# A change to a kernel

A Trainium2 kernel in raw Bass. Each change is traced through the code before it is run; then its result is given, and at the end why.

## The inputs

From the reference program:

~~~python
kernel_name = 'mk_macaron_d4_jaxref_r8_46a4c3'
~~~

The reference program's inputs, by name, type and shape:

~~~text
L0_attn_x: float32 [2, 1024, 128]
L0_attn_log_A: float32 [128]
L0_attn_B_w: float32 [128, 128]
L0_attn_B_b: float32 [128]
L0_attn_C_w: float32 [128, 128]
L0_attn_C_b: float32 [128]
L0_ffn_cn_w1: float32 [128, 128]
L0_ffn_cn_b1: float32 [128]
L0_ffn_cn_w2: float32 [128, 64]
L0_ffn_cn_b2: float32 [64]
L0_ffn_cn_w3: float32 [64, 32]
L0_ffn_cn_b3: float32 [32]
L0_ffn_cn_w4: float32 [32, 1]
L0_ffn_cn_b4: float32 [1]
L0_ffn_gc_w1: float32 [128, 64]
L0_ffn_gc_b1: float32 [64]
L0_ffn_gc_w2: float32 [64, 32]
L0_ffn_gc_b2: float32 [32]
L0_ffn_gc_w3: float32 [32, 1]
L0_ffn_gc_b3: float32 [1]
L0_ffn_adaptive_range: float32 [1]
L1_attn_Wq: float32 [128, 128]
L1_attn_bq: float32 [128]
L1_attn_Wk: float32 [128, 128]
L1_attn_bk: float32 [128]
L1_attn_Wv: float32 [128, 128]
L1_attn_bv: float32 [128]
L1_attn_Wo: float32 [128, 128]
L1_attn_bo: float32 [128]
L1_ffn_router_w: float32 [128, 8]
L1_ffn_up_w: float32 [7, 128, 512]
L1_ffn_gate_w: float32 [7, 128, 512]
L1_ffn_down_w: float32 [7, 512, 128]
L1_ffn_shared_up_w: float32 [128, 512]
L1_ffn_shared_gate_w: float32 [128, 512]
L1_ffn_shared_down_w: float32 [512, 128]
L2_attn_norm_w: float32 [128]
L2_attn_norm_b: float32 [128]
L2_attn_qkv_w: float32 [384, 128]
L2_attn_qkv_b: float32 [384]
L2_attn_proj_w: float32 [128, 128]
L2_attn_proj_b: float32 [128]
L2_ffn_w1_w: float32 [512, 128]
L2_ffn_w1_s: float32 [512]
L2_ffn_w2_w: float32 [512, 128]
L2_ffn_w2_s: float32 [512]
L2_ffn_h1_w: float32 [512, 512]
L2_ffn_h1_s: float32 [512]
L2_ffn_h2_w: float32 [512, 512]
L2_ffn_h2_s: float32 [512]
L2_ffn_w3_w: float32 [128, 512]
L2_ffn_w3_s: float32 [128]
L3_attn_norm1_w: float32 [128]
L3_attn_norm2_w: float32 [128]
L3_attn_g_wq: float32 [128, 128]
L3_attn_g_kv_down: float32 [128, 32]
L3_attn_g_k_up: float32 [32, 32]
L3_attn_g_v_up: float32 [32, 32]
L3_attn_g_wo: float32 [128, 128]
L3_attn_l_wq: float32 [128, 128]
L3_attn_l_wk: float32 [128, 32]
L3_attn_l_wv: float32 [128, 32]
L3_attn_l_wo: float32 [128, 128]
L3_ffn_Wg: float32 [128, 32]
L3_ffn_W1: float32 [32, 128, 64]
L3_ffn_W2: float32 [32, 64, 128]
L3_ffn_W3: float32 [32, 128, 64]
L3_ffn_Ws1: float32 [128, 128]
L3_ffn_Ws2: float32 [128, 128]
L3_ffn_Ws3: float32 [128, 128]
~~~

## The kernel

This version passes the check below. Parts that the changes do not touch are left out, as marked.

~~~python
from contextlib import ExitStack
import numpy as np
import concourse.bass as bass
from concourse import mybir
ALU = mybir.AluOpType
ACT = mybir.ActivationFunctionType
AX = mybir.AxisListType
F32 = mybir.dt.float32
BF16 = mybir.dt.bfloat16
U16 = mybir.dt.uint16
I32 = mybir.dt.int32
P = 128
D = 128
NB, T = 2, 1024
N = NB * T
NT = N // P
CH = 512
NC = N // CH
TPC = CH // P
LN_EPS = 1e-5
# ... lines 21 to 35 left out
L3_COLS, L3_W = columns([
# ... lines 37 to 41 left out
class Steps:
    def __init__(self, eng, sem):
        self.eng, self.sem, self.n = eng, sem, 0
    def did(self, ins):
        ins.then_inc(self.sem, 1)
        self.n += 1
        return self.n
    def after(self, n):
        self.eng.wait_ge(self.sem, n)
    def chain(self, ins):
        self.after(self.did(ins))
class Core:
    def __init__(self, nc, ctx):
        self.nc, self.ctx = nc, ctx
        self.stage_sems = []
        self.x = self.sb(ctx, "x", [P, NT, D])
        self.xn = self.sb(ctx, "xn", [P, NT, D])
        self.xnT = self.sb(ctx, "xnT", [P, N])
        self.stats = self.sb(ctx, "stats", [P, NT, 6])
        self.meanvar = self.sb(ctx, "meanvar", [P, NT, 2])
        self.rstd = self.sb(ctx, "rstd", [P, NT])
        self.zero = self.sb(ctx, "zero", [P, D])
        self.mhalf = self.sb(ctx, "mhalf", [P, NT])
        self.const = self.sb(ctx, "const", [P, CONST_W])
        self.psum = ctx.enter_context(nc.psum_tensor("psum", [P, 8, CH], F32))
    def sb(self, ctx, name, shape, dt=F32):
        return ctx.enter_context(self.nc.sbuf_tensor(name, shape, dt))
# ... lines 69 to 72 left out
    def sem(self, ctx, name):
        s = self.nc.alloc_semaphore(name, num=self.first_stage_sem + len(self.stage_sems))
        self.stage_sems.append(s)
        return s
# ... lines 77 to 84 left out
    def c(self, name):
        a, w = CONST_COLS[name]
        return self.const[:, a:a + w]
class LayerNorm:
    BANKS = (6, 7)
    def __init__(self, core, ctx, tag, x_in=None, banks=BANKS):
# ... lines 91 to 93 left out
        self.var_ready = core.sem(ctx, tag + "var_ready")
        self.eps_added = core.sem(ctx, tag + "eps_added")
        self.rstd_ready = core.sem(ctx, tag + "rstd_ready")
        self.stat_step = core.sem(ctx, tag + "stat_step")
        self.xn_ready = core.sem(ctx, tag + "xn_ready")
        self.turned = core.sem(ctx, tag + "turned")
        self.xnT_ready = core.sem(ctx, tag + "xnT_ready")
    def vector(self, v):
        k = self.k
        def statistics(c):
# ... lines 104 to 108 left out
            for t in tiles:
                v.wait_ge(self.stat_step, t + 1)
                ins = v.bn_aggr(k.meanvar[:, t, :], k.stats[:, t, :])
                ins.then_inc(self.var_ready, 1)
        def normalise(c):
            v.wait_ge(self.var_ready, TPC * (c + 1))
            v.wait_ge(self.rstd_ready, c + 1)
            for t in range(TPC * c, TPC * (c + 1)):
                v.tensor_scalar(k.xn[:, t, :], k.x[:, t, :], k.meanvar[:, t, 0:1], k.rstd[:, t:t + 1],
                                ALU.subtract, ALU.mult).then_inc(self.xn_ready, 1)
        statistics(0)
        for c in range(NC):
            if c + 1 < NC:
# ... lines 122 to 134 stand in the diff
            pe.wait_ge(self.xnT_ready, c - 1)
        for t in range(TPC):
            pe.wait_ge(self.xn_ready, TPC * c + t + 1)
            ins = pe.transpose(k.psum[:, self.banks[c % 2], t * P:(t + 1) * P], k.xn[:, TPC * c + t, :], k.c("ident"))
        ins.then_inc(self.turned, 1)
    def scalar(self, act, c):
        k = self.k
        act.wait_ge(self.turned, c + 1)
        act.activation(k.xnT[:, c * CH:(c + 1) * CH], k.psum[:, self.banks[c % 2], :], ACT.Copy).then_inc(self.xnT_ready, 1)
def first_loads(core, sp, dram, loads):
    def chunk(c):
        rows = dram["x"][c * CH:(c + 1) * CH, :].rearrange("(t p) d -> p t d", p=P)
        sp.dma_start(core.x[:, TPC * c:TPC * (c + 1), :], rows).then_inc(core.x_in[c], 16)
# ... lines 148 to 150 left out
    tile, name, sem = loads[0]
# ... lines 152 to 154 left out
def later_loads(core, sp, dram, loads, sorted_x, cleared):
    K = sorted_x.shape[0] // P
    for tile, name, sem in loads[1:]:
        sp.dma_start(tile, dram[name]).then_inc(sem, 16)
    sp.wait_ge(core.zero_set, 1)
    sp.dma_start(sorted_x.rearrange("(k p) d -> p k d", p=P), core.zero[:, :].unsqueeze(1).broadcast_to([P, K, D])).then_inc(cleared, 16)
def coupling_stage(core, w0, w0_in, tag, loading=None):
# ... lines 162 to 165 left out
    def w(name, rows=P):
        a, n = L0_COLS[name]
        return w0[0:rows, a:a + n]
    with ExitStack() as ctx:
        ln = LayerNorm(core, ctx, tag, core.x_in if loading else None)
# ... lines 171 to 180 left out
        slope = core.sb(ctx, tag + "slope", [P, 2])
# ... lines 182 to 185 left out
        dve_step = core.sem(ctx, tag + "dve_step")
# ... lines 187 to 195 left out
        block = core.block(ctx)
# ... lines 197 to 204 left out
        def _(g):
            if loading:
                g.memset(core.mhalf[:, :], -0.5).then_inc(core.mhalf_set, 1)
                g.wait_ge(core.mhalf_set, 1)
            ln.pool(g)
# ... lines 210 to 315 left out
def scan_stage(core, w0, tag):
    nc = core.nc
    CPB = T // CH
    def w(name, rows=P):
        a, n = L0_COLS[name]
        return w0[0:rows, a:a + n]
    with ExitStack() as ctx:
        ln = LayerNorm(core, ctx, tag)
# ... lines 324 to 329 left out
        dve_step = core.sem(ctx, tag + "dve_step")
# ... lines 331 to 334 left out
        block = core.block(ctx)
        @block.gpsimd
        def _(g):
            ln.pool(g)
        @block.scalar
        def _(act):
            act.activation(decay[:, :], w("log_A"), ACT.Sigmoid).then_inc(decay_ready, 1)
            for c in range(NC):
                ln.scalar(act, c)
                act.wait_ge(bx_pe, c + 1)
                act.activation(bx[:, c, :], core.psum[:, c, :], ACT.Identity, bias=w("B_b")).then_inc(bx_ready, 1)
# ... lines 346 to 380 left out
def top1_stage(core, w1, w1_in, dram_experts, sorted_x, sorted_y, cleared, scattered, gathered, call, tag):
    nc = core.nc
    E, HT = 8, 4
    H = HT * P
    GATE_AT, UP_AT, DOWN_AT = 0, H, 2 * H
    BLOCKS = (N + (E - 1) * (P - 1)) // P
# ... lines 387 to 392 left out
    with ExitStack() as ctx:
        ln = LayerNorm(core, ctx, tag)
        logit = core.sb(ctx, tag + "logit", [P, NT, E])
        prob = core.sb(ctx, tag + "prob", [P, NT, E])
        first = core.sb(ctx, tag + "first", [P, NT, E])
        chosen = core.sb(ctx, tag + "chosen", [P, E, NT])
        most = core.sb(ctx, tag + "most", [P, NT])
        total = core.sb(ctx, tag + "total", [P, NT])
# ... lines 401 to 410 left out
        table = core.sb(ctx, tag + "table", [P, BLOCKS], I32)
        experts = core.sb(ctx, tag + "experts", [P, E - 1, 3 * H])
        shared = core.sb(ctx, tag + "shared", [P, 3 * H])
        rows = [core.sb(ctx, f"{tag}rows{odd}", [P, D]) for odd in range(2)]
# ... lines 415 to 422 left out
        dve_step = core.sem(ctx, tag + "dve_step")
# ... lines 424 to 428 left out
        table_ready = core.sem(ctx, tag + "table_ready")
# ... lines 430 to 442 left out
        spilled = core.sem(ctx, tag + "spilled")
        block = core.block(ctx)
# ... lines 445 to 544 left out
            def turn(pair, odd):
                pe.wait_ge(rows_in[odd], pair * 16 + 16)
                reach(pe, rowsT_ready, pair * 2 + odd)
                pe.transpose(core.psum[:, TURN, 0:P], rows[odd][:, :], core.c("ident")).then_inc(turn_pe, 1)
# ... lines 549 to 596 left out
        def _(v):
# ... lines 598 to 660 left out
            def turned(k, odd):
# ... lines 662 to 664 left out
            def step(pair, odd, parts):
# ... lines 666 to 670 left out
                if 2 in parts:
                    v.wait_ge(down_pe, k + DOWN0 - 1)
                    dst = outs[:, bass.ds(k - 2, 1), :].rearrange("p o d -> p (o d)")
# ... lines 674 to 681 left out
def mlp_stage(core, w2, w2_in, tag):
    nc = core.nc
    HT = 4
    def w(name, j=0):
        a, n = L2_COLS[name]
        return w2[:, a + j * P:a + (j + 1) * P] if n > HT else w2[:, a + j:a + j + 1]
    with ExitStack() as ctx:
        ln = LayerNorm(core, ctx, tag)
# ... lines 690 to 703 left out
        block = core.block(ctx)
# ... lines 705 to 707 left out
        def _(g):
            ln.pool(g)
# ... lines 710 to 728 left out
        def _(pe):
# ... lines 730 to 745 left out
            with pe.Fori(0, NC) as c:
                for layer, name in ((0, "h1T"), (1, "h2T")):
                    for j in range(HT):
# ... lines 749 to 752 left out
                        for i in range(HT):
                            src = h0[:, i, bass.ds(c * CH, CH)] if layer == 0 else h1[:, i, :]
# ... lines 755 to 783 left out
class Norm:
    BANKS = (6, 7)
    def __init__(self, core, ctx, tag, src, dst, rms=False, eps=LN_EPS):
        self.k, self.src, self.dst, self.rms, self.eps = core, src, dst, rms, eps
        self.square = core.sb(ctx, tag + "square", [P, NT])
        self.stat_step = core.sem(ctx, tag + "stat_step")
        self.var_ready = core.sem(ctx, tag + "var_ready")
        self.pool_step = core.sem(ctx, tag + "pool_step")
        self.rstd_ready = core.sem(ctx, tag + "rstd_ready")
        self.xn_ready = core.sem(ctx, tag + "xn_ready")
        self.turned = core.sem(ctx, tag + "turned")
        self.xnT_ready = core.sem(ctx, tag + "xnT_ready")
    def vector(self, v):
# ... lines 797 to 804 left out
        def normalise(c):
# ... lines 806 to 819 left out
    def pool(self, g):
        k = self.k
        s = Steps(g, self.pool_step)
        for c in range(NC):
            a, b = TPC * c, TPC * (c + 1)
            g.wait_ge(self.var_ready, b)
            var, mean, r = k.meanvar[:, a:b, 1], k.meanvar[:, a:b, 0], k.rstd[:, a:b]
# ... lines 827 to 832 left out
    def tensor(self, pe, c):
        k = self.k
        if c >= 2:
            pe.wait_ge(self.xnT_ready, c - 1)
        for t in range(TPC):
            pe.wait_ge(self.xn_ready, TPC * c + t + 1)
            ins = pe.transpose(k.psum[:, self.BANKS[c % 2], t * P:(t + 1) * P], self.dst[:, TPC * c + t, :], k.c("ident"))
        ins.then_inc(self.turned, 1)
    def scalar(self, act, c, gain=1.0, bias=0.0):
        k = self.k
        act.wait_ge(self.turned, c + 1)
        act.activation(k.xnT[:, c * CH:(c + 1) * CH], k.psum[:, self.BANKS[c % 2], :], ACT.Identity, bias=bias, scale=gain).then_inc(self.xnT_ready, 1)
def norm_stage(core, tag):
    with ExitStack() as ctx:
        ln = Norm(core, ctx, tag, core.x, core.xn)
        block = core.block(ctx)
        @block.gpsimd
        def _(g):
            ln.pool(g)
        @block.vector
        def _(v):
            ln.vector(v)
class Split:
    PARTS = 3
    def __init__(self, core, ctx, tag, rows, scratch):
        self.k, self.rows, self.scratch = core, rows, scratch
        self.parts = [core.sb(ctx, f"{tag}parts{i}", [r, self.PARTS, 2, CH], BF16) for i, r in enumerate(rows)]
        self.rest = [core.sb(ctx, f"{tag}rest{i}", [r, CH]) for i, r in enumerate(rows)]
        self.heads_pe = core.sem(ctx, tag + "heads_pe")
        self.part_ready = core.sem(ctx, tag + "part_ready")
        self.rest_ready = core.sem(ctx, tag + "rest_ready")
        self.spilled = [[core.sem(ctx, f"{tag}spilled{i}{odd}") for odd in range(2)] for i in range(2)]
    def parted(self, c, p, i):
        return 2 * (self.PARTS * c + p) + i + 1
    def left(self, c, p, i):
        return 2 * ((self.PARTS - 1) * c + p - 1) + i + 1
    def scalar(self, act, c, sources):
        for p in range(self.PARTS):
            for i, source in enumerate(sources):
                if p == 0:
                    act.wait_ge(self.heads_pe, 2 * c + i + 1)
                    if c >= 2:
                        act.wait_ge(self.spilled[i][c % 2], 16 * (c // 2))
                else:
                    act.wait_ge(self.rest_ready, self.left(c, p, i))
                    source = self.rest[i][:, :]
                act.activation(self.parts[i][:, p, c % 2, :], source, ACT.Copy).then_inc(self.part_ready, 1)
    def vector(self, v, c, sources):
        for p in range(1, self.PARTS):
            for i, source in enumerate(sources):
                v.wait_ge(self.part_ready, self.parted(c, p - 1, i))
                if p > 1:
                    v.wait_ge(self.rest_ready, self.left(c, p - 1, i))
                elif c:
                    v.wait_ge(self.rest_ready, self.left(c - 1, self.PARTS - 1, i))
                v.tensor_tensor(self.rest[i][:, :], source if p == 1 else self.rest[i][:, :], self.parts[i][:, p - 1, c % 2, :],
                                ALU.subtract).then_inc(self.rest_ready, 1)
# ... lines 890 to 898 stand in the diff
            dst = self.scratch[1][:, b, :, at:at + CH].rearrange("p r t -> r p t")
        sp.dma_start(dst, self.parts[i][:, :, c % 2, :]).then_inc(self.spilled[i][c % 2], 16)
    def landed(self, sp):
# ... lines 902 to 907 stand in the diff
    nc = core.nc
    QK = 2 * 2 * D
    def w(name, rows=P):
        a, n = L1_COLS[name]
        return w3[0:rows, a:a + n]
    with ExitStack() as ctx:
        ln = LayerNorm(core, ctx, tag)
        sp_ = Split(core, ctx, tag, (P, P), scratch)
        cosed = core.sb(ctx, tag + "cosed", [P, 2 * D])
        sined = core.sb(ctx, tag + "sined", [P, 2 * D])
        heads = core.sb(ctx, tag + "heads", [P, 2, 2, D])
        qk_pe = core.sem(ctx, tag + "qk_pe")
        qk = core.sb(ctx, tag + "qk", [P, QK])
        biased = core.sem(ctx, tag + "biased")
        cos_step = core.sem(ctx, tag + "cos_step")
        heads_ready = core.sem(ctx, tag + "heads_ready")
        turned = core.sem(ctx, tag + "turned_qk")
        block = core.block(ctx)
        QK_BANK, V_BANK, T_BANK = (0, 1), (2, 3), (4, 5, 6, 7)
        def turned_bank(c, i):
            return core.psum[:, T_BANK[2 * (c % 2) + i], :]
        @block.gpsimd
        def _(g):
            ln.pool(g)
        @block.sync
        def _(sp):
            for c in range(NC):
                for i in range(2):
                    sp_.sync(sp, c, i)
            sp_.landed(sp)
        @block.tensor
        def _(pe):
# ... lines 940 to 942 left out
            def turn(t):
# ... lines 944 to 946 left out
                elif t == TPC:
                    pe.wait_ge(ln.xnT_ready, NC)
                pe.wait_ge(heads_ready, t + 1)
# ... lines 950 to 955 left out
            for t in range(NT):
# ... lines 957 to 959 left out
                xt = core.xnT[:, t * P:(t + 1) * P]
# ... lines 961 to 967 left out
        def _(act):
            act.wait_ge(w3_in, 16)
            for c in range(NC):
                ln.scalar(act, c)
            for c in range(NC):
                sp_.scalar(act, c, [turned_bank(c, i) for i in range(2)])
        @block.vector
        def _(v):
            v.wait_ge(w3_in, 16)
            ln.vector(v)
            def table(name, t):
                a, n = L1_COLS[name]
                tab = w3[:, a + (t % (T // P)) * HD:a + (t % (T // P)) * HD + HD]
                return tab.unsqueeze(1).unsqueeze(3).broadcast_to([P, 2 * HEADS // GROUP, HD, GROUP])
            def grouped(a):
                return a.rearrange("p (g d h) -> p g d h", d=HD, h=GROUP)
            for t in range(NT):
# ... lines 985 to 989 left out
                ps = qk[:, :].rearrange("p (r f) -> p r f", r=2)
# ... lines 991 to 993 left out
                v.tensor_tensor(grouped(cosed[:, :]), grouped(ps[:, 0, :]), table("cos", t), ALU.mult).then_inc(cos_step, 1)
                v.tensor_tensor(grouped(sined[:, :]), grouped(ps[:, 1, :]), table("sin", t), ALU.mult).then_inc(cos_step, 1)
# ... lines 996 to 1005 left out
KT = T // P
SCALE = HD ** -0.5
GPB = HEADS // GROUP
GROUPS = NB * GPB
HALVES = T // CH
KPH = KT // HALVES
# ... lines 1012 to 1032 left out
def attend_guarded_stage(core, masks, masks_in, v_all, scratch, ones, w_out, w_out_in, b_out, out, tag):
    nc = core.nc
    PARTS = Split.PARTS
    ROWS = PARTS ** 2 * HD
    KROWS = ROWS + PARTS
    G = GROUP
    RING = 3
    STACK = (HALVES + 1) * PARTS * 16
    PROBS = 4
    LAG = 2
    SLOTS = 3
    MAX_BANK = (3, 4, 5)
    O_BANK = (6, 7)
    CHAIN = G * KPH
    blocks = causal_blocks()
    BLOCKS = len(blocks)
# ... lines 1049 to 1094 left out
    with ExitStack() as ctx:
# ... lines 1096 to 1105 left out
        rest = core.sb(ctx, tag + "rest", [CHAIN, 2, P])
# ... lines 1107 to 1131 left out
        block = core.block(ctx)
        SPLITS = 2 * PARTS - 1
# ... lines 1134 to 1274 left out
            def turn(n, half):
                pe.wait_ge(o_copied, 2 * n + half + 1)
                for t in range(KPH):
                    ins = pe.transpose(core.psum[:, O_BANK[half], t * P:(t + 1) * P], o[:, half, t * P:(t + 1) * P], core.c("ident"))
                ins.then_inc(o_turned, 1)
# ... lines 1280 to 1283 left out
            def project(c, bank):
                pe.wait_ge(oT_ready, c + 1)
                for t in range(TPC):
                    ins = pe.matmul(core.psum[:, bank, t * P:(t + 1) * P], core.xnT[:, c * CH + t * P:c * CH + (t + 1) * P], w_out, start=True, stop=True)
                ins.then_inc(y_pe, 1)
# ... lines 1289 to 1383 left out
            def add(c, bank):
                v.wait_ge(y_pe, c + 1)
                v.wait_ge(bias_added, c + 1)
                tiles = slice(TPC * c, TPC * (c + 1))
                y = core.psum[:, bank, :].rearrange("p (t d) -> p t d", d=D)
                v.tensor_tensor(out[:, tiles, :], out[:, tiles, :], y, ALU.add).then_inc(y_added, 1)
# ... lines 1390 to 1403 left out
def attend_causal_stage(core, masks, masks_in, v_all, scratch, w_out, w_out_in, out, tag):
    nc = core.nc
    PARTS = Split.PARTS
    ROWS = PARTS ** 2 * HD
    G = GROUP
    RING = 3
    STACK = (HALVES + 1) * PARTS * 16
    PROBS = 4
    LAG = 2
    SLOTS = 3
    O_BANK = (6, 7)
    blocks = causal_blocks()
    BLOCKS = len(blocks)
# ... lines 1417 to 1455 left out
        block = core.block(ctx)
# ... lines 1457 to 1525 left out
            def turn(n, half):
                pe.wait_ge(o_copied, 2 * n + half + 1)
                for t in range(KPH):
                    ins = pe.transpose(core.psum[:, O_BANK[half], t * P:(t + 1) * P], o[:, half, t * P:(t + 1) * P], core.c("ident"))
                ins.then_inc(o_turned, 1)
# ... lines 1531 to 1534 left out
            def project(c, bank):
                pe.wait_ge(oT_ready, c + 1)
                for t in range(TPC):
                    ins = pe.matmul(core.psum[:, bank, t * P:(t + 1) * P], core.xnT[:, c * CH + t * P:c * CH + (t + 1) * P], w_out, start=True, stop=True)
                ins.then_inc(y_pe, 1)
# ... lines 1540 to 1616 left out
            def add(c, bank):
                v.wait_ge(y_pe, c + 1)
                tiles = slice(TPC * c, TPC * (c + 1))
                y = core.psum[:, bank, :].rearrange("p (t d) -> p t d", d=D)
                v.tensor_tensor(out[:, tiles, :], out[:, tiles, :], y, ALU.add).then_inc(y_added, 1)
# ... lines 1622 to 1639 left out
def attend_band_stage(core, masks, masks_in, v_all, scratch, window, w_out, w_out_in, out, also, tag):
    nc = core.nc
    PARTS = Split.PARTS
# ... lines 1643 to 1650 left out
    WIDE = P + window
# ... lines 1652 to 1679 left out
        block = core.block(ctx)
# ... lines 1681 to 1695 left out
        def _(g):
            s = Steps(g, set_up)
            s.chain(g.memset(vslot[:, :, :, :], 0.0))
            s.chain(g.memset(vslot[:, :, :, HD:HD + 1], 1.0))
            for n in range(GROUPS):
                if n >= 2:
                    g.wait_ge(pv_pe, (n - 1) * KT)
                a = n % GPB * HD
                g.tensor_copy(vslot[:, n % 2, :, 0:HD], v_all[:, n // GPB * KT:(n // GPB + 1) * KT, a:a + HD]).then_inc(vslot_ready, 1)
# ... lines 1705 to 1740 left out
            def turn(n, half):
                pe.wait_ge(o_copied, 2 * n + half + 1)
                for t in range(KPH):
                    ins = pe.transpose(core.psum[:, O_BANK + half, t * P:(t + 1) * P], o[:, half, t * P:(t + 1) * P], core.c("ident"))
                ins.then_inc(o_turned, 1)
# ... lines 1746 to 1835 left out
def channels_stage(core, w4, w4_in, tag):
    nc = core.nc
    SCALE = 1.0 / T ** 0.5
    KT = T // P
    S_BANK, M_BANK = (4, 5), (6, 7)
    def w(name, rows=P):
        a, n = L2A_COLS[name]
        return w4[0:rows, a:a + n]
    with ExitStack() as ctx:
        xr = core.sb(ctx, tag + "xr", [P, NT, D])
        ln = Norm(core, ctx, tag, core.xn, xr)
# ... lines 1847 to 1851 left out
        total = core.sb(ctx, tag + "total", [P, NB])
# ... lines 1853 to 1855 left out
        v_ready = core.sem(ctx, tag + "v_ready")
        score_pe = core.sem(ctx, tag + "score_pe")
        dve_step = core.sem(ctx, tag + "dve_step")
# ... lines 1859 to 1865 left out
        block = core.block(ctx)
        @block.gpsimd
        def _(g):
            ln.pool(g)
# ... lines 1870 to 1947 left out
def top4_stage(core, w5, w5_in, dram_experts, dram_factor, tag):
    nc = core.nc
    E, TOP, CAPACITY = 32, 4, 4 * N * 4 // 32
# ... lines 1951 to 1955 left out
    SLOTS, FACTORS, PRODS, HIDS = 5, 3, LAG + 2, 2
# ... lines 1957 to 1963 left out
    with ExitStack() as ctx:
        ln = LayerNorm(core, ctx, tag, banks=(0, 1))
# ... lines 1966 to 1974 left out
        total = core.sb(ctx, tag + "total", [P, NT])
        places = core.sb(ctx, tag + "places", [P, NT])
        factor = core.sb(ctx, tag + "factor", [P, NT, E])
        before = core.sb(ctx, tag + "before", [P, P])
        turned = core.sb(ctx, tag + "turned", [P, NC, P])
# ... lines 1980 to 1988 left out
        dve_step = core.sem(ctx, tag + "dve_step")
# ... lines 1990 to 2010 left out
        block = core.block(ctx)
# ... lines 2012 to 2031 left out
        def _(sp):
# ... lines 2033 to 2046 left out
            for t in range(TPC):
                rows = dram_factor.rearrange("e (c t q) -> t e c q", t=TPC, q=P)[t]
# ... lines 2049 to 2082 left out
        def _(pe):
# ... lines 2084 to 2097 left out
            def turn():
                pe.wait_ge(factor_ready, 1)
                pe.wait_ge(ranks_read, 1)
                for c in range(NC):
                    ins = pe.transpose(core.psum[:, TURNED, c * P:(c + 1) * P], factor[:, TPC * c:TPC * (c + 1), :].rearrange("p t e -> p (t e)"), core.c("ident"))
                ins.then_inc(turn_pe, 1)
# ... lines 2104 to 2165 left out
            v.tensor_tensor(before[:, :], core.c("earlier"), core.c("ones"), ALU.subtract).then_inc(before_set, 1)
# ... lines 2167 to 2219 left out
                if n + 2 - LAG < STEPS:
                    weigh(n + 2 - LAG)
            for n in range(STEPS + 2 - LAG, STEPS):
                weigh(n)
            for c in range(NC):
                v.wait_ge(down_pe, STEPS - NC + c + 1)
                xs = core.x[:, TPC * c:TPC * (c + 1), :].rearrange("p t d -> p (t d)")
                s.did(v.scalar_tensor_tensor(xs, core.psum[:, c, :], 0.5, xs, ALU.mult, ALU.add))
def gqa_project_stage(core, w5, w5_in, v_all, scratch, kind, tag):
    nc = core.nc
    EPS = 1e-6
    KV = 4
# ... lines 2232 to 2377 stand in the diff
        stored = core.sem(ctx, "stored")
        block = core.block(ctx)
        @block.sync
        def _(sp):
            sp.dma_start(dram_out.rearrange("(t p) d -> p t d", p=P), core.x[:, :, :]).then_inc(stored, 16)
            sp.wait_ge(stored, 16)
            for _, _, sem in loads:
                sp.wait_ge(sem, 16)
def build(nc, dram, dram_out):
    with ExitStack() as ctx:
        core = Core(nc, ctx)
# ... lines 2389 to 2393 left out
        w5 = core.sb(ctx, "w5", [P, L3_W])
        masks = core.sb(ctx, "masks", [P, MASK_W], BF16)
        w0_in, w1_in, w2_in, w3_in, w4_in, w5_in, masks_in = (
            core.weight_sem(ctx, f"{n}_in") for n in ("w0", "w1", "w2", "w3", "w4", "w5", "masks"))
        scattered = core.weight_sem(ctx, "scattered")
        gathered = [core.weight_sem(ctx, f"gathered{t}") for t in range(NT)]
        loads = [(w0[:, :], "w0", w0_in), (w1[:, :], "w1", w1_in), (w3[:, :], "w3", w3_in), (masks[:, :].bitcast(U16), "masks", masks_in),
                 (w2[:, :], "w2", w2_in), (w4[:, :], "w4", w4_in), (w5[:, :], "w5", w5_in)]
        scratch = [nc.dram_tensor("scratch_q", (Split.PARTS, NB, HALVES, P, CH), BF16, kind="Internal").ap(),
                   nc.dram_tensor("scratch_k", (Split.PARTS, NB, P, T), BF16, kind="Internal").ap()]
        scratch3 = [scratch[0], nc.dram_tensor("scratch_k3", (Split.PARTS, NB, 4 * HD, T), BF16, kind="Internal").ap()]
        def part(tile, cols):
            def of(name, rows=P):
                a, n = cols[name]
                return tile[0:rows, a:a + n]
            return of
        w3_, w5_ = part(w3, L1_COLS), part(w5, L3_COLS)
        BLOCKS = N // P + 6
        sorted_x = nc.dram_tensor("sorted_x", ((BLOCKS + 1) * P, D), F32, kind="Internal").ap()
        sorted_y = nc.dram_tensor("sorted_y", (BLOCKS * P, D), F32, kind="Internal").ap()
        cleared = core.weight_sem(ctx, "cleared")
        core.x_in = [core.weight_sem(ctx, f"x_in{c}") for c in range(NC)]
        core.const_in = core.weight_sem(ctx, "const_in")
        core.zero_set = core.weight_sem(ctx, "zero_set")
        core.mhalf_set = core.weight_sem(ctx, "mhalf_set")
        coupling_stage(core, w0, w0_in, "c1_", (lambda sp: first_loads(core, sp, dram, loads), lambda sp: later_loads(core, sp, dram, loads, sorted_x, cleared)))
        scan_stage(core, w0, "s_")
        coupling_stage(core, w0, w0_in, "c2_")
        top1_stage(core, w1, w1_in, dram["experts1"], sorted_x, sorted_y, cleared, scattered, gathered, 0, "m1_")
        with ExitStack() as actx:
            v_all = core.sb(actx, "a1_v_all", [P, NT, D])
            rope_project_stage(core, w3, w3_in, v_all, scratch, "p1_")
            attend_guarded_stage(core, masks, masks_in, v_all, scratch, dram["ones"], w3_("o"), w3_in, (w3_("ones", 1), w3_("o_b", 1)), core.x, "a1_")
        top1_stage(core, w1, w1_in, dram["experts1"], sorted_x, sorted_y, cleared, scattered, gathered, 1, "m2_")
        mlp_stage(core, w2, w2_in, "f1_")
        norm_stage(core, "n1_")
        channels_stage(core, w4, w4_in, "h_")
# ... lines 2431 to 2437 stand in the diff
                gqa_project_stage(core, w5, w5_in, v_all, scratch3, kind, kind + "p_")
                if kind == "g":
                    attend_causal_stage(core, masks, masks_in, v_all, scratch3, w5_("g_o"), w5_in, core.xn, "ga_")
                else:
                    attend_band_stage(core, masks, masks_in, v_all, scratch3, 32, w5_("l_o"), w5_in, core.x, core.xn, "la_")
        top4_stage(core, w5, w5_in, dram["experts3"], factors, "t2_")
        store_stage(core, dram_out, loads)
def packed(cols, width, parts):
    out = np.zeros((P, width), np.float32)
    for name, a in parts.items():
        at, w = cols[name]
        a = np.asarray(a)
        if a.ndim == 1:
            a = a[:, None] if w == 1 else np.broadcast_to(a[None, :], (P, w))
# ... lines 2452 to 2455 left out
def laid_out(i):
# ... lines 2457 to 2459 left out
    for dst, src, sign in ((0, 2, 1), (1, 3, -1), (2, 0, -1), (3, 1, 1)):
        twist[src * q:(src + 1) * q, dst * q:(dst + 1) * q] = sign * np.eye(q)
# ... lines 2462 to 2477 left out
        both = np.concatenate([w, shared[None]])
# ... lines 2479 to 2485 left out
    def rope_tables(base, interleaved):
# ... lines 2487 to 2489 left out
        cos, sin = np.cos(angle), np.sin(angle)
# ... lines 2491 to 2495 left out
    cos, sin = rope_tables(10000.0, False)
    def grouped(w):
        return w.reshape(w.shape[0], -1, GROUP, HD).swapaxes(2, 3).reshape(w.shape)
# ... lines 2499 to 2519 left out
    def turned(z):
# ... lines 2521 to 2539 left out
def kernel(**inputs):
# ... lines 2541 to 2544 left out
    dram = {k[:-5]: nc.dram_tensor(k, v.shape, mybir.dt.from_np(v.dtype), kind="ExternalInput").ap() for k, v in arrays.items()}
# ... lines 2546 to 2549 left out
~~~

## The check

Each version is built for the chip and then run in the instruction-level simulator with its race detector on. The run must end, and the outputs must be finite and agree with the reference within bounds. A version can fail by a data race, a semaphore race, a deadlock, NaN or inf, wrong values, a read of memory that it has not written, or a refusal by the build. The simulator fills memory that was never written with NaN and refuses most reads of bytes that still belong to an earlier tile.

## Change 1, to the kernel above

~~~diff
--- before.py
+++ after.py
@@ -122,13 +122,15 @@
                 statistics(c + 1)
             normalise(c)
     def pool(self, g):
+        for c in range(NC):
+            self.pool_chunk(g, c)
+    def pool_chunk(self, g, c):
         k = self.k
-        for c in range(NC):
-            a, b = TPC * c, TPC * (c + 1)
-            g.wait_ge(self.var_ready, b)
-            g.tensor_scalar(k.rstd[:, a:b], k.meanvar[:, a:b, 1], LN_EPS, None, ALU.add).then_inc(self.eps_added, 1)
-            g.wait_ge(self.eps_added, c + 1)
-            g.tensor_tensor(k.rstd[:, a:b], k.rstd[:, a:b], k.mhalf[:, a:b], ALU.pow).then_inc(self.rstd_ready, 1)
+        a, b = TPC * c, TPC * (c + 1)
+        g.wait_ge(self.var_ready, b)
+        g.tensor_scalar(k.rstd[:, a:b], k.meanvar[:, a:b, 1], LN_EPS, None, ALU.add).then_inc(self.eps_added, 1)
+        g.wait_ge(self.eps_added, c + 1)
+        g.tensor_tensor(k.rstd[:, a:b], k.rstd[:, a:b], k.mhalf[:, a:b], ALU.pow).then_inc(self.rstd_ready, 1)
     def tensor(self, pe, c):
         k = self.k
         if c >= 2:
@@ -890,9 +892,11 @@
     def read(self, pe, c):
         pe.wait_ge(self.rest_ready, self.left(c, 1, 1))
         pe.wait_ge(self.part_ready, self.parted(c, 0, 1))
+    def done(self, sp, c, i):
+        sp.wait_ge(self.part_ready, self.parted(c, self.PARTS - 1, i))
     def sync(self, sp, c, i):
         b, at = divmod(c * CH, T)
-        sp.wait_ge(self.part_ready, self.parted(c, self.PARTS - 1, i))
+        self.done(sp, c, i)
         if i == 0:
             dst = self.scratch[0][:, b, at // CH, :, :].rearrange("p r t -> r p t")
         else:
@@ -902,6 +906,44 @@
         for i in range(2):
             for odd in range(2):
                 sp.wait_ge(self.spilled[i][odd], 16 * NC // 2)
+class PartedSplit(Split):
+    def __init__(self, core, ctx, tag, rows, scratch):
+        super().__init__(core, ctx, tag, rows, scratch)
+        self.second = [core.sb(ctx, f"{tag}second{i}", [r, CH]) for i, r in enumerate(rows)]
+        self.part_done = [core.sem(ctx, f"{tag}part_done{p}") for p in range(self.PARTS)]
+        self.second_ready = core.sem(ctx, tag + "second_ready")
+    def copy(self, act, c, p, sources):
+        for i in range(2):
+            if p == 0:
+                act.wait_ge(self.heads_pe, 2 * c + i + 1)
+                if c >= 2:
+                    act.wait_ge(self.spilled[i][c % 2], 16 * (c // 2))
+                source = sources[i]
+            elif p == 1:
+                act.wait_ge(self.rest_ready, 2 * c + i + 1)
+                source = self.rest[i][:, :]
+            else:
+                act.wait_ge(self.second_ready, 2 * c + i + 1)
+                source = self.second[i][:, :]
+            act.activation(self.parts[i][:, p, c % 2, :], source, ACT.Copy).then_inc(self.part_done[p], 1)
+    def first_rest(self, v, c, sources):
+        for i in range(2):
+            v.wait_ge(self.part_done[0], 2 * c + i + 1)
+            if c:
+                v.wait_ge(self.part_done[1], 2 * (c - 1) + i + 1)
+                v.wait_ge(self.second_ready, 2 * (c - 1) + i + 1)
+            v.tensor_tensor(self.rest[i][:, :], sources[i], self.parts[i][:, 0, c % 2, :], ALU.subtract).then_inc(self.rest_ready, 1)
+    def second_rest(self, g, c):
+        for i in range(2):
+            g.wait_ge(self.part_done[1], 2 * c + i + 1)
+            if c:
+                g.wait_ge(self.part_done[2], 2 * (c - 1) + i + 1)
+            g.tensor_tensor(self.second[i][:, :], self.rest[i][:, :], self.parts[i][:, 1, c % 2, :], ALU.subtract).then_inc(self.second_ready, 1)
+    def read(self, pe, c):
+        pe.wait_ge(self.rest_ready, 2 * c + 2)
+    def done(self, sp, c, i):
+        for p in range(self.PARTS):
+            sp.wait_ge(self.part_done[p], 2 * c + i + 1)
 HEADS, HD = 16, 8
 GROUP = 4
 def rope_project_stage(core, w3, w3_in, v_all, scratch, tag):
@@ -2232,146 +2274,265 @@
     QK = D + KV * HD
     VW = KV * HD
     LATENT = 32
+    HN = QK // HD
+    FULL = kind == "g"
     def w(name, rows=P):
         a, n = L3_COLS[name]
         return w5[0:rows, a:a + n]
     with ExitStack() as ctx:
         xr = core.sb(ctx, tag + "xr", [P, NT, D])
-        ln = Norm(core, ctx, tag, core.xn, xr, rms=True, eps=EPS)
-        sp_ = Split(core, ctx, tag, (P, VW), scratch)
+        sp_ = PartedSplit(core, ctx, tag, (P, VW), scratch)
+        first = LayerNorm(core, ctx, tag + "x_") if FULL else None
+        squares = core.sb(ctx, tag + "squares", [P, D])
+        power = core.sb(ctx, tag + "power", [P, NT])
         latent = core.sb(ctx, tag + "latent", [LATENT, N])
-        cosed = core.sb(ctx, tag + "cosed", [P, TPC, QK])
-        sined = core.sb(ctx, tag + "sined", [P, TPC, QK])
+        table = core.sb(ctx, tag + "table", [P, T // P, 2, HD * GROUP])
+        turned_by = core.sb(ctx, tag + "turned_by", [P, TPC, 2 * QK])
         heads = core.sb(ctx, tag + "heads", [P, 2, TPC, QK])
-        square = core.sb(ctx, tag + "squares", [P, TPC, QK])
-        HN = QK // HD
+        square = core.sb(ctx, tag + "square", [P, TPC, QK])
+        total = core.sb(ctx, tag + "total", [P, TPC, HN])
         mean = core.sb(ctx, tag + "mean", [P, TPC, HN])
         root = core.sb(ctx, tag + "root", [P, TPC, HN])
         slope = core.sb(ctx, tag + "slope", [P, TPC, HN])
+        scale = core.sb(ctx, tag + "scale", [P, TPC, HN])
+        power_ready = core.sem(ctx, tag + "power_ready")
+        pool_step = core.sem(ctx, tag + "pool_step")
+        rms_ready = core.sem(ctx, tag + "rms_ready")
+        xr_ready = core.sem(ctx, tag + "xr_ready")
+        xr_turned = core.sem(ctx, tag + "xr_turned")
+        xnT_ready = core.sem(ctx, tag + "xnT_ready_r")
+        table_ready = core.sem(ctx, tag + "table_ready")
         latent_pe = core.sem(ctx, tag + "latent_pe")
         latent_ready = core.sem(ctx, tag + "latent_ready")
         qkv_pe = core.sem(ctx, tag + "qkv_pe")
         v_ready = core.sem(ctx, tag + "v_ready")
-        cos_step = core.sem(ctx, tag + "cos_step")
-        dve_step = core.sem(ctx, tag + "dve_step")
+        turned_ready = core.sem(ctx, tag + "turned_ready")
+        summed = core.sem(ctx, tag + "summed")
+        squared = core.sem(ctx, tag + "squared")
+        reduced = core.sem(ctx, tag + "reduced")
         mean_ready = core.sem(ctx, tag + "mean_ready")
         root_ready = core.sem(ctx, tag + "root_ready")
+        inverse_ready = core.sem(ctx, tag + "inverse_ready")
+        scale_ready = core.sem(ctx, tag + "scale_ready")
         heads_ready = core.sem(ctx, tag + "heads_ready")
         block = core.block(ctx)
-        QKV_BANK, T_BANK = (0, 1, 2, 3), (4, 5)
+        QKV_BANK, T_BANK, LN_BANK = (0, 1, 2, 3), (4, 5), (6, 7)
         LAT_BANK = T_BANK
         turned = [core.psum[0:n, bank, :] for n, bank in zip((D, VW), T_BANK)]
-        @block.gpsimd
-        def _(g):
-            ln.pool(g)
+        def heads_of_chunk(a):
+            return a.rearrange("p t (g d h) -> p (t g) h d", d=HD, h=GROUP)
+        def per_head(a):
+            return a.rearrange("p t (g h) -> p (t g) h", h=GROUP)
         @block.sync
         def _(sp):
             for c in range(NC):
                 for i in range(2):
                     sp_.sync(sp, c, i)
             sp_.landed(sp)
+        @block.gpsimd
+        def _(g):
+            s = Steps(g, pool_step)
+            g.wait_ge(w5_in, 16)
+            for r, name in enumerate(("cos", "sin")):
+                a, n = L3_COLS[kind + name]
+                src = w5[:, a:a + n].rearrange("p (t d) -> p t d", d=HD).unsqueeze(3).broadcast_to([P, T // P, HD, GROUP])
+                g.tensor_copy(table[:, :, r, :].rearrange("p t (d h) -> p t d h", h=GROUP), src).then_inc(table_ready, 1)
+            def rms(c):
+                g.wait_ge(power_ready, TPC * (c + 1))
+                r = core.rstd[:, TPC * c:TPC * (c + 1)]
+                s.chain(g.tensor_scalar(r, power[:, TPC * c:TPC * (c + 1)], 1.0 / D, EPS, ALU.mult, ALU.add))
+                g.tensor_tensor(r, r, core.mhalf[:, TPC * c:TPC * (c + 1)], ALU.pow).then_inc(rms_ready, 1)
+            def add(c):
+                g.wait_ge(turned_ready, TPC * (c + 1))
+                if c >= 2:
+                    g.wait_ge(sp_.heads_pe, 2 * (c - 1))
+                g.tensor_tensor(heads[:, c % 2, :, :], turned_by[:, :, 0:QK], turned_by[:, :, QK:2 * QK], ALU.add).then_inc(summed, 1)
+            def newton(c):
+                g.wait_ge(inverse_ready, c + 1)
+                s.chain(g.tensor_tensor(slope[:, :, :], root[:, :, :], root[:, :, :], ALU.mult))
+                s.chain(g.tensor_tensor(slope[:, :, :], slope[:, :, :], mean[:, :, :], ALU.mult))
+                s.chain(g.tensor_scalar(slope[:, :, :], slope[:, :, :], -0.5, 1.5, ALU.mult, ALU.add))
+                if c:
+                    g.wait_ge(heads_ready, c)
+                g.tensor_tensor(scale[:, :, :], root[:, :, :], slope[:, :, :], ALU.mult).then_inc(scale_ready, 1)
+            if FULL:
+                first.pool_chunk(g, 0)
+            for c in range(NC):
+                if FULL and c + 1 < NC:
+                    first.pool_chunk(g, c + 1)
+                rms(c)
+            add(0)
+            for c in range(NC):
+                g.wait_ge(reduced, c + 1)
+                if c:
+                    g.wait_ge(scale_ready, c)
+                g.tensor_scalar(mean[:, :, :], total[:, :, :], 1.0 / HD, EPS, ALU.mult, ALU.add).then_inc(mean_ready, 1)
+                g.wait_ge(mean_ready, c + 1)
+                newton(c)
+                if c + 1 < NC:
+                    add(c + 1)
+                if c:
+                    sp_.second_rest(g, c - 1)
+            sp_.second_rest(g, NC - 1)
         @block.tensor
         def _(pe):
             pe.wait_ge(w5_in, 16)
-            for c in range(NC):
-                ln.tensor(pe, c)
-            if kind == "g":
-                for c in range(NC):
-                    pe.wait_ge(ln.xnT_ready, c + 1)
-                    if c >= 2:
-                        pe.wait_ge(latent_ready, c - 1)
-                    pe.matmul(core.psum[0:LATENT, LAT_BANK[c % 2], :], w("g_down"), core.xnT[:, c * CH:(c + 1) * CH],
-                              start=True, stop=True).then_inc(latent_pe, 1)
+            def turn_x(c):
+                if c >= 2:
+                    pe.wait_ge(xnT_ready, c - 1)
+                for t in range(TPC):
+                    pe.wait_ge(xr_ready, TPC * c + t + 1)
+                    ins = pe.transpose(core.psum[:, LN_BANK[c % 2], t * P:(t + 1) * P], xr[:, TPC * c + t, :], core.c("ident"))
+                ins.then_inc(xr_turned, 1)
+            def latents(c):
+                pe.wait_ge(xnT_ready, c + 1)
+                if c >= 2:
+                    pe.wait_ge(latent_ready, c - 1)
+                pe.matmul(core.psum[0:LATENT, LAT_BANK[c % 2], :], w("g_down"), core.xnT[:, c * CH:(c + 1) * CH],
+                          start=True, stop=True).then_inc(latent_pe, 1)
+            def project(c):
+                pe.wait_ge(xnT_ready, c + 1)
+                if FULL:
+                    pe.wait_ge(latent_ready, c + 1)
+                for t in range(TPC * c, TPC * (c + 1)):
+                    if c:
+                        pe.wait_ge(turned_ready, t - TPC + 1)
+                        pe.wait_ge(v_ready, t - TPC + 1)
+                    xt = core.xnT[:, t * P:(t + 1) * P]
+                    bank = core.psum[:, QKV_BANK[t % TPC], :]
+                    if FULL:
+                        lt = latent[:, t * P:(t + 1) * P]
+                        pe.matmul(bank[:, 0:D], xt, w("g_q"), start=True, stop=True)
+                        pe.matmul(bank[:, QK:QK + D], xt, w("g_qr"), start=True, stop=True)
+                        pe.matmul(bank[:, D:QK], lt, w("g_k", LATENT), start=True, stop=True)
+                        ins = pe.matmul(bank[:, QK + D:2 * QK + VW], lt, w("g_krv", LATENT), start=True, stop=True)
+                    else:
+                        ins = pe.matmul(bank[:, 0:2 * QK + VW], xt, w("l_qkv"), start=True, stop=True)
+                    ins.then_inc(qkv_pe, 1)
             def turn(c):
                 pe.wait_ge(heads_ready, c + 1)
                 if c:
                     sp_.read(pe, c - 1)
+                elif FULL:
+                    pe.wait_ge(latent_ready, NC)
                 for i, (a, n) in enumerate(((0, D), (D, VW))):
                     for t in range(TPC):
                         ins = pe.transpose(core.psum[0:n, T_BANK[i], t * P:(t + 1) * P], heads[:, c % 2, t, a:a + n], core.c("ident"))
                     ins.then_inc(sp_.heads_pe, 1)
-            for t in range(NT):
-                if t >= TPC:
-                    pe.wait_ge(cos_step, 2 * (t - TPC + 1))
-                    pe.wait_ge(v_ready, t - TPC + 1)
-                pe.wait_ge(ln.xnT_ready, t // TPC + 1)
-                xt = core.xnT[:, t * P:(t + 1) * P]
-                bank = core.psum[:, QKV_BANK[t % TPC], :]
-                if kind == "l":
-                    ins = pe.matmul(bank[:, 0:2 * QK + VW], xt, w("l_qkv"), start=True, stop=True)
-                else:
-                    pe.wait_ge(latent_ready, t // TPC + 1)
-                    lt = latent[:, t * P:(t + 1) * P]
-                    pe.matmul(bank[:, 0:D], xt, w("g_q"), start=True, stop=True)
-                    pe.matmul(bank[:, QK:QK + D], xt, w("g_qr"), start=True, stop=True)
-                    pe.matmul(bank[:, D:QK], lt, w("g_k", LATENT), start=True, stop=True)
-                    ins = pe.matmul(bank[:, QK + D:2 * QK + VW], lt, w("g_krv", LATENT), start=True, stop=True)
-                ins.then_inc(qkv_pe, 1)
-                if t % TPC == TPC - 1 and t > TPC:
-                    turn(t // TPC - 1)
-            turn(NC - 1)
+            turn_x(0)
+            turn_x(1)
+            if FULL:
+                latents(0)
+            turn_x(2)
+            if FULL:
+                latents(1)
+            project(0)
+            turn_x(3)
+            if FULL:
+                latents(2)
+                latents(3)
+            for c in range(NC):
+                if c + 1 < NC:
+                    project(c + 1)
+                turn(c)
         @block.scalar
         def _(act):
             act.wait_ge(w5_in, 16)
-            for c in range(NC):
-                ln.scalar(act, c, gain=w("norm1" if kind == "g" else "norm2"))
-            if kind == "g":
-                for c in range(NC):
-                    act.wait_ge(latent_pe, c + 1)
-                    act.activation(latent[:, c * CH:(c + 1) * CH], core.psum[0:LATENT, LAT_BANK[c % 2], :], ACT.Copy).then_inc(latent_ready, 1)
-            for t in range(NT):
-                act.wait_ge(cos_step, 2 * (t + 1))
-                act.activation(v_all[:, t, :], core.psum[:, QKV_BANK[t % TPC], 2 * QK:2 * QK + VW], ACT.Copy).then_inc(v_ready, 1)
-                if t % TPC == TPC - 1:
-                    act.wait_ge(mean_ready, t // TPC + 1)
-                    act.activation(root[:, :, :], mean[:, :, :], ACT.Sqrt).then_inc(root_ready, 1)
-                if t % TPC == 2 and t > TPC:
-                    sp_.scalar(act, t // TPC - 1, turned)
-            sp_.scalar(act, NC - 1, turned)
+            def power_of(c):
+                for t in range(TPC * c, TPC * (c + 1)):
+                    if FULL:
+                        act.wait_ge(first.xn_ready, t + 1)
+                    if t:
+                        act.wait_ge(power_ready, t)
+                    act.activation(squares[:, :], core.xn[:, t, :], ACT.Square, accum_out=power[:, t:t + 1]).then_inc(power_ready, 1)
+            def normalise(c):
+                act.wait_ge(rms_ready, c + 1)
+                for t in range(TPC * c, TPC * (c + 1)):
+                    act.activation(xr[:, t, :], core.xn[:, t, :], ACT.Copy, scale=core.rstd[:, t:t + 1]).then_inc(xr_ready, 1)
+            def turned_x(c):
+                act.wait_ge(xr_turned, c + 1)
+                act.activation(core.xnT[:, c * CH:(c + 1) * CH], core.psum[:, LN_BANK[c % 2], :], ACT.Copy,
+                               scale=w("norm1" if FULL else "norm2")).then_inc(xnT_ready, 1)
+            def latents(c):
+                act.wait_ge(latent_pe, c + 1)
+                act.activation(latent[:, c * CH:(c + 1) * CH], core.psum[0:LATENT, LAT_BANK[c % 2], :], ACT.Copy).then_inc(latent_ready, 1)
+            def values(c):
+                for t in range(TPC * c, TPC * (c + 1)):
+                    act.wait_ge(turned_ready, t + 1)
+                    act.activation(v_all[:, t, :], core.psum[:, QKV_BANK[t % TPC], 2 * QK:2 * QK + VW], ACT.Copy).then_inc(v_ready, 1)
+            def squares_of(c):
+                act.wait_ge(summed, c + 1)
+                if c:
+                    act.wait_ge(reduced, c)
+                act.activation(square[:, :, :], heads[:, c % 2, :, :], ACT.Square).then_inc(squared, 1)
+            power_of(0)
+            power_of(1)
+            normalise(0)
+            turned_x(0)
+            power_of(2)
+            normalise(1)
+            turned_x(1)
+            if FULL:
+                latents(0)
+            power_of(3)
+            normalise(2)
+            turned_x(2)
+            if FULL:
+                latents(1)
+            normalise(3)
+            turned_x(3)
+            if FULL:
+                latents(2)
+                latents(3)
+            values(0)
+            squares_of(0)
+            for c in range(NC):
+                act.wait_ge(mean_ready, c + 1)
+                if c:
+                    act.wait_ge(scale_ready, c)
+                act.activation(root[:, :, :], mean[:, :, :], ACT.Sqrt).then_inc(root_ready, 1)
+                if c:
+                    sp_.copy(act, c - 1, 1, turned)
+                if c + 1 < NC:
+                    values(c + 1)
+                    squares_of(c + 1)
+                sp_.copy(act, c, 0, turned)
+                if c:
+                    sp_.copy(act, c - 1, 2, turned)
+            sp_.copy(act, NC - 1, 1, turned)
+            sp_.copy(act, NC - 1, 2, turned)
         @block.vector
         def _(v):
             v.wait_ge(w5_in, 16)
-            s = Steps(v, dve_step)
-            ln.vector(v)
-            def table(name, t):
-                a, n = L3_COLS[kind + name]
-                tab = w5[:, a + (t % (T // P)) * HD:a + (t % (T // P)) * HD + HD]
-                return tab.unsqueeze(1).unsqueeze(3).broadcast_to([P, HN // GROUP, HD, GROUP])
-            def grouped(a):
-                return a.rearrange("p (g d h) -> p g d h", d=HD, h=GROUP)
-            def by_head(a):
-                return a.rearrange("p t (g d h) -> p (t g) h d", d=HD, h=GROUP)
-            def per_head(a):
-                return a.rearrange("p t (g h) -> p (t g) h", h=GROUP)
-            def split(c):
-                v.wait_ge(sp_.heads_pe, 2 * c + 2)
-                sp_.vector(v, c, turned)
-            for c in range(NC):
-                for k in range(TPC):
-                    t = c * TPC + k
-                    ps = core.psum[:, QKV_BANK[t % TPC], :]
+            if FULL:
+                first.vector(v)
+            v.wait_ge(table_ready, 2)
+            def turn_by(c):
+                if c:
+                    v.wait_ge(summed, c)
+                for t in range(TPC * c, TPC * (c + 1)):
                     v.wait_ge(qkv_pe, t + 1)
-                    if c:
-                        v.wait_ge(dve_step, 8 * c)
-                    for dst, a, name in ((cosed, 0, "cos"), (sined, QK, "sin")):
-                        v.tensor_tensor(grouped(dst[:, k, :]), grouped(ps[:, a:a + QK]), table(name, t), ALU.mult).then_inc(cos_step, 1)
-                    if k == TPC - 1 and c:
-                        split(c - 1)
-                hc = heads[:, c % 2, :, :]
-                v.wait_ge(cos_step, 2 * TPC * (c + 1))
-                s.chain(v.tensor_tensor(hc, cosed[:, :, :], sined[:, :, :], ALU.add))
-                s.chain(v.tensor_tensor(square[:, :, :], hc, hc, ALU.mult))
-                s.chain(v.tensor_reduce(per_head(mean[:, :, :]), by_head(square[:, :, :]), AX.X, ALU.add))
-                v.tensor_scalar(mean[:, :, :], mean[:, :, :], 1.0 / HD, EPS, ALU.mult, ALU.add).then_inc(mean_ready, 1)
+                    dst = turned_by[:, t % TPC, :].rearrange("p (r g f) -> p r g f", r=2, f=HD * GROUP)
+                    src = core.psum[:, QKV_BANK[t % TPC], 0:2 * QK].rearrange("p (r g f) -> p r g f", r=2, f=HD * GROUP)
+                    by = table[:, t % (T // P), :, :].unsqueeze(2).broadcast_to([P, 2, HN // GROUP, HD * GROUP])
+                    v.tensor_tensor(dst, src, by, ALU.mult).then_inc(turned_ready, 1)
+            turn_by(0)
+            for c in range(NC):
+                v.wait_ge(squared, c + 1)
+                if c:
+                    v.wait_ge(mean_ready, c)
+                v.tensor_reduce(per_head(total[:, :, :]), heads_of_chunk(square[:, :, :]), AX.X, ALU.add).then_inc(reduced, 1)
+                if c:
+                    sp_.first_rest(v, c - 1, turned)
                 v.wait_ge(root_ready, c + 1)
-                s.chain(v.reciprocal(root[:, :, :], root[:, :, :]))
-                s.chain(v.tensor_tensor(slope[:, :, :], root[:, :, :], root[:, :, :], ALU.mult))
-                s.chain(v.tensor_tensor(slope[:, :, :], slope[:, :, :], mean[:, :, :], ALU.mult))
-                s.chain(v.tensor_scalar(slope[:, :, :], slope[:, :, :], -0.5, 1.5, ALU.mult, ALU.add))
-                s.chain(v.tensor_tensor(root[:, :, :], root[:, :, :], slope[:, :, :], ALU.mult))
-                h4 = hc.rearrange("p t (g d h) -> p (t g) d h", d=HD, h=GROUP)
-                v.tensor_tensor(h4, h4, per_head(root[:, :, :]).unsqueeze(2).broadcast_to([P, TPC * HN // GROUP, HD, GROUP]), ALU.mult).then_inc(heads_ready, 1)
-            split(NC - 1)
+                v.reciprocal(root[:, :, :], root[:, :, :]).then_inc(inverse_ready, 1)
+                if c + 1 < NC:
+                    turn_by(c + 1)
+                v.wait_ge(scale_ready, c + 1)
+                h = heads[:, c % 2, :, :].rearrange("p t (g d h) -> p (t g) d h", d=HD, h=GROUP)
+                by = per_head(scale[:, :, :]).unsqueeze(2).broadcast_to([P, TPC * HN // GROUP, HD, GROUP])
+                v.tensor_tensor(h, h, by, ALU.mult).then_inc(heads_ready, 1)
+            sp_.first_rest(v, NC - 1, turned)
 def store_stage(core, dram_out, loads):
     nc = core.nc
     with ExitStack() as ctx:
@@ -2431,7 +2592,6 @@
         mlp_stage(core, w2, w2_in, "f2_")
         factors = nc.dram_tensor("factors", (32, N), F32, kind="Internal").ap()
         top4_stage(core, w5, w5_in, dram["experts3"], factors, "t1_")
-        norm_stage(core, "n2_")
         for kind in "gl":
             with ExitStack() as actx:
                 v_all = core.sb(actx, kind + "_v_all", [P, NT, 32])
~~~

### Trace

1. Hunks in order.
   - `LayerNorm.pool` now calls a new `pool_chunk(g, c)`.
   - `Split.sync` calls a new `done`.
   - `PartedSplit` is new: `second`, `part_done[0..2]`, `second_ready`.
   - In `gqa_project_stage`, `Norm` gives way to Square sums on scalar, powers on gpsimd and, for "g", a `LayerNorm` named `first`.
   - `cosed`/`sined` become `turned_by` plus `table`. The adds and the Newton step move to gpsimd. PSUM banks are 0-3 (QKV), 4-5 (latents, turned heads) and 6-7 (xr).
   - `norm_stage(core, "n2_")` is removed.

2. `pool_chunk` keeps the old body: `var_ready` at 4(c+1), `eps_added` at c+1, then `rstd_ready`. `pool` loops c = 0..3, so other stages keep their instructions. `Split.done` holds the same wait as before.

3. Who writes `core.xn` once norm_stage is gone? For "g", `first.vector(v)` writes (x-mean)*rstd. `power_of` waits `first.xn_ready` at t+1 before it reads a tile. For "l", `core.xn` is the output of attend_causal, an earlier stage. The source is available in both.

4. Does `rms(c)` overwrite rstd while LayerNorm still reads it? `rms(c)` waits `power_ready` at 4(c+1), and each power in "g" followed `xn_ready` for its tile. The vector read of that column has therefore completed. Gpsimd order is chunk 0, chunk 1, rms(0), chunk 2, rms(1). Vector order is statistics 0, statistics 1, normalise 0. No circle forms.

5. Scalar normalisation. `squares` is rewritten only after `power_ready` reaches t. Scaling by 1.0/D, adding EPS and raising to -0.5 gives the RMS factor. `activation(..., ACT.Copy, scale=core.rstd[:, t:t + 1])` has a pointer scale. The Trainium skill's "ScalarE: Activation LUTs" gives ACTIVATE a scale as immediate or [128,1] pointer, but does not spell out the builder's rule for Copy. No printed line refuses it. `accum_out` is likewise an output of that engine.

6. Prologue, "g". PE: turn_x 0, 1, latents 0, turn_x 2, latents 1, project 0, turn_x 3, latents 2, 3. Scalar: turned_x 0, 1, latents 0, turned_x 2, latents 1, turned_x 3, latents 2, 3.
   - turn_x(2) needs `xnT_ready` 1 and turn_x(3) needs 2.
   - latents(2) needs `latent_ready` 1.
   - project(0) needs `latent_ready` 1.

   Each wait is met by an earlier item of the other queue. Gpsimd passes rms(3) once power_of(3) is done, which needs only latents(0) before it.

7. PSUM banks 0-3: vector reads columns 0:320, and `values` waits `turned_ready` t+1 before reading 320:352, so the two readers do not meet. PE at t=4 waits `turned_ready` 1 and `v_ready` 1; at t=15 it waits 12 and 12. Width 352 is under 512 columns.

8. Banks 4-5: turn(0) in "g" waits `latent_ready` NC. turn(c) waits `rest_ready` 2c through `read(pe, c - 1)`. first_rest waits `part_done[0]` for the same i, so scalar and vector reads of one bank are ordered, and both precede the next turn. With scalar on i=1 and vector on i=0, the banks are 5 and 4.

9. Tables and shapes. QK = 128+32 = 160 and HN = 20. `table` is [P,8,2,32]; the broadcast copy has free shape 8,8,4 in both operands. `turn_by` has free shape 2,5,32 in dst, src and by. r=0 is cosine on 0:160 and r=1 sine on 160:320, as before. The add takes the two halves. Vector waits `table_ready` 2, the full count.

10. Small buffers, c=0, then c=1:
   - `turned_by` is rewritten after `summed` c.
   - `square` is rewritten after `reduced` c.
   - `total` is rewritten after `mean_ready` c.
   - `mean(c)` follows newton(c-1), which waited `inverse_ready`, so Sqrt has read it.
   - `root` is rewritten after `scale_ready` c.
   - `scale` is rewritten after `heads_ready` c.
   - `slope(c)` is written after `scale_ready` c was waited.
   - The heads slot for c=2 waits `heads_pe` 2, and for c=3 waits 4: both transposes of chunk c-2 are done.

   Gpsimd read-after-write pairs on these buffers use `s.chain` or `mean_ready`. The skill page on GPSIMD says program order alone is no barrier between cores, and these waits supply one.

11. Could the steady loop lock? For c=0: squared 1, reduced 1, mean_ready 1, root_ready 1, inverse_ready 1, scale_ready 1. turn_by(1) needs project(1), which needs values(0), already done. Scalar's values(1) and squares_of(1) follow turn_by(1) and add(1). Vector issues heads_ready 1, PE turn(0), scalar copy(0,0).
   For c=1: vector reduces, then first_rest(0) needs part_done[0] 2, met. Scalar Sqrt, then copy(0,1) needs rest_ready 2, met. project(2) precedes turn(1) and needs values(1), met. add(2) needs heads_pe 2, met. second_rest(0) follows, and copy(0,2) takes its result after copy(1,0).
   This trip closes.

12. Middle trip c=2: first_rest(1) needs part_done[1] 2 and second_ready 2, both from trip 1. copy(2,0) needs `spilled[i][0]` 16, from the DMA of chunk 0, whose three part counts are reached. add(3) needs heads_pe 4, from turn(1). Last: first_rest(3) needs second_ready 6, from second_rest(2) in gpsimd's trip 3. second_rest(3) needs part_done[2] 6, from scalar's trip 3. copy(3,2) ends the chain. `landed` waits 32, two DMAs of 16 each.

13. Is `rest` safe with two readers? first_rest waits part_done[1] and second_ready for c-1, covering scalar and gpsimd. `second` is rewritten after part_done[2] for c-1. parts[1] is reused at c+2 behind the spill, which needed part_done[2], itself after second_ready. All three parts are written before the DMA reads.

14. Each new semaphore has one incrementing engine, and intermediate DMA counts are not ambiguous: the next DMA into a slot's semaphore is issued only after scalar's copy passed its wait.

15. Gpsimd touches SBUF only: `second_rest` reads `rest` and `parts`, `add` reads `turned_by`. Names: `squares` and `square` differ, and `x_` prefixes the LayerNorm semaphores. The stage's printed tiles plus v_all come to about 56 KB, while top1's experts, shared, outs and others pass 60 KB, so space should hold. No printed line gives the allocator's semaphore limit; this stage takes 38 for "g".

16. Weighing: no fault followed from the printed lines. The riskiest new access is the overwrite of `rest[i]` beside gpsimd's read, closed by `v.wait_ge(self.second_ready, 2 * (c - 1) + i + 1)`. The remaining doubt is the builder's treatment of Copy with a pointer scale. The forecast is a pass.

Verdict before the run: it passes the check (chance of passing: 83 in 100).

### Result

The version passed the check. It also gave the right result on a Trainium2 chip.

## Why change 1 passed

A near version failed with a data race:

~~~text
PsumBankConflict: PSUM bank conflict (core 0): Activation READ(psum) and the earlier DVE READ(psum) both use PSUM bank 0, partitions 0-31, and nothing orders them: the earlier instruction is DVE instruction #1651 and engine Activation is only synchronized with DVE instructions through #1650.
Prior Instruction I-12723 : DVE TensorTensor wait:S[gp_qkv_pe]>=1 out=[dt.float32@gp_turned_by_set:[[1280, 128], [1, 320]]] in=[dt.float32@psum_set:[[4096, 128], [1, 320]], dt.float32@gp_table_set:[[512, 128], [32, 2], [0, 5], [1, 32]]] op=AluOpType.mult  update:S[gp_turned_ready]++1
[cut]
~~~

From that version to this one:

~~~diff
--- before.py
+++ after.py
@@ -2459,5 +2459,5 @@
             def values(c):
                 for t in range(TPC * c, TPC * (c + 1)):
-                    act.wait_ge(qkv_pe, t + 1)
+                    act.wait_ge(turned_ready, t + 1)
                     act.activation(v_all[:, t, :], core.psum[:, QKV_BANK[t % TPC], 2 * QK:2 * QK + VW], ACT.Copy).then_inc(v_ready, 1)
             def squares_of(c):
@@ -2480,5 +2480,4 @@
             if FULL:
                 latents(1)
-            values(0)
             normalise(3)
             turned_x(3)
@@ -2486,4 +2485,5 @@
                 latents(2)
                 latents(3)
+            values(0)
             squares_of(0)
             for c in range(NC):
~~~

The easiest place to break is the QKV bank, which two engines read. For each tile, DVE multiplies columns `0:2 * QK` and Activation copies `2 * QK:2 * QK + VW`. The columns are disjoint, but the bank and partitions are the same. The Trainium skill's PSUM page counts read against read as a collision there, disjoint columns included, so the two reads must be ordered.

The line that orders them is `act.wait_ge(turned_ready, t + 1)` in `values`. The DVE multiply raises `turned_ready` when it completes. In the other direction, `project` waits for both `turned_ready` and `v_ready` at `t - TPC + 1` before it refills the bank, and DVE's next read there waits for `qkv_pe`.

The near version had `act.wait_ge(qkv_pe, t + 1)`. That count released both readers on the same matmul. The message names DVE #1651, which waits `S[gp_qkv_pe]>=1` and reads 320 columns of bank 0, with Activation synchronised only through #1650. The Activation reader is likely the `v_all` copy, since the message's text for it is cut. Moving `values(0)` below `latents(3)` alone would leave the pair unordered (not run).

The rule comes from the message and the PSUM page.

The trace in hindsight. Step 7 decided it: it names the bank's two readers, the `turned_ready` wait between them, and the refill waits 1 and 12.

Step 6 is false in "which needs only latents(0) before it". Ahead of `power_of(3)` on the scalar queue also stand `normalise(0)`, `turned_x(0)`, `normalise(1)` and `turned_x(1)`, and it waits for `first.xn_ready` up to 16. Those waits are met too, so the conclusion stands.

Step 15's count of 38 semaphores is right, and its printed tiles add up to 55,936 bytes. Its 60 KB for top1 rested on left-out lines, and no printed line gives the semaphore limit. The pass settles both space doubts, and the pass with the chip run settles step 5's doubt about Copy with a pointer scale.

To carry over. When a change splits the reads of one PSUM bank and quadrant between the Vector and Scalar engines, check that one reader is ordered after the other's completion, directly or through another engine's waits; a shared wait for the matmul that filled the bank does not order them, even for disjoint columns.
